# A change to a kernel

A Trainium2 kernel in Tile for eight cores. Each change is traced through the code before it is run; then its result is given, and at the end why.

## The inputs

From the reference program:

~~~python
kernel_name = 'mk_prb_d1_jaxref_r8_a4035f'
~~~

The reference program's inputs, by name, type and shape, before any split over the cores:

~~~text
L0_attn_hidden_states: bfloat16 [16, 256, 128]
L0_attn_Wq: bfloat16 [128, 128]
L0_attn_bq: bfloat16 [128]
L0_attn_Wk: bfloat16 [128, 128]
L0_attn_bk: bfloat16 [128]
L0_attn_Wv: bfloat16 [128, 128]
L0_attn_bv: bfloat16 [128]
L0_ffn_norm1_w: bfloat16 [128]
L0_ffn_norm2_w: bfloat16 [128]
L0_ffn_Wq: bfloat16 [128, 128]
L0_ffn_Wdkv: bfloat16 [64, 128]
L0_ffn_Wuk: bfloat16 [128, 64]
L0_ffn_Wuv: bfloat16 [128, 64]
L0_ffn_Wo: bfloat16 [128, 128]
L0_ffn_ln_g: bfloat16 [64]
L0_ffn_ln_b: bfloat16 [64]
L0_ffn_gate_w: bfloat16 [4, 128]
L0_ffn_gate_b: bfloat16 [4]
L0_ffn_W1: bfloat16 [4, 512, 128]
L0_ffn_b1: bfloat16 [4, 512]
L0_ffn_W2: bfloat16 [4, 128, 512]
L0_ffn_b2: bfloat16 [4, 128]
~~~

## The kernel

This version passes the check below.

~~~python
import ml_dtypes
import numpy as np
from concourse import bass, mybir
from concourse.libnrt import (
    CoreAddress,
    get_dma_mask_from_physical,
    logical_to_physical_core_id,
)
F32 = mybir.dt.float32
BF16 = mybir.dt.bfloat16
ACT = mybir.ActivationFunctionType
ALU = mybir.AluOpType
AX = mybir.AxisListType
ENG = mybir.EngineType
SAFE = 70.0
def input_shard_spec():
    return {"L0_attn_hidden_states": (("core_a", "core_b", "hbm"), None, None)}
def _consts():
    p = np.arange(128)
    ident = np.eye(128)
    rot = np.zeros((128, 128))
    for h in range(16):
        for d in range(4):
            rot[8 * h + d + 4, 8 * h + d] = -1.0
            rot[8 * h + d, 8 * h + d + 4] = 1.0
    jm = np.zeros((128, 4))
    jm[p, (p // 8) % 4] = 1.0
    ho = np.zeros((128, 16))
    ho[p, p // 8] = 1.0
    a = np.concatenate([ident, rot, jm, ho, np.ones((128, 1))], axis=1)
    freq = 1.0 / 10000.0 ** ((p % 4) / 4.0)
    ang = freq[:, None] * np.arange(256)[None, :]
    avg = np.zeros((128, 128))
    avg[p, p // 2] = 0.25
    row0 = np.zeros((128, 128))
    row0[0] = 1.0
    b = np.concatenate([np.cos(ang), np.sin(ang), avg, row0], axis=1)
    key = np.arange(256)[None, None, :]
    qry = 2 * p[:, None, None] + np.arange(2)[None, :, None]
    c = np.where(key <= qry, 0.0, -1e30).reshape(128, 512)
    return [t.astype(ml_dtypes.bfloat16) for t in (a, b, c)]
def kernel(tc, ins, outs):
    nc = tc.nc
    I = {k.replace("L0_", ""): v for k, v in ins.items()}
    out = outs[0]
    x_in = I["attn_hidden_states"]
    ca_np, cb_np, cc_np = _consts()
    ca_d = nc.inline_tensor(ca_np)
    cb_d = nc.inline_tensor(cb_np)
    cc_d = nc.inline_tensor(cc_np)
    v, s, g_, t_ = nc.vector, nc.scalar, nc.gpsimd, nc.tensor
    with (
        tc.sbuf_pool(name="sb", bufs=1) as sb,
        tc.psum_pool(name="psS", bufs=2) as psS,
        tc.psum_pool(name="psO", bufs=1) as psO,
        tc.psum_pool(name="psA", bufs=3) as psA,
    ):
        def T(shape, dt, name):
            return sb.tile(shape, dt, name=name)
        def R(shape, dt, name, bufs=2):
            return sb.tile(shape, dt, name=name, tag=name, bufs=bufs)
        def PA(shape, dt=F32):
            return psA.tile(shape, dt, name="pa", tag="pa")
        def PO(shape=(128, 2, 16, 9)):
            return psO.tile(list(shape), F32, name="po", tag="po")
        def PSS(shape, dt=F32):
            return psS.tile(shape, dt, name="S", tag="S")
        x = T([128, 4, 128], BF16, "x")
        nc.sync.dma_start(
            out=x[:].rearrange("p (b a) d -> p b (a d)", a=2), in_=x_in.rearrange("b (p a) d -> p b (a d)", a=2)
        )
        ca = T([128, ca_np.shape[1]], BF16, "ca")
        s.dma_start(out=ca[:], in_=ca_d[:, :])
        ident, IR = ca[:, 0:128], ca[:, 0:256]
        jmask, hones, one1 = ca[:, 256:260], ca[:, 260:276], ca[:, 276:277]
        cols = T([128, 4], BF16, "cols")
        def column(eng, k, nm, n=128):
            eng.dma_start(out=cols[0:n, k : k + 1], in_=I[nm].rearrange("(p o) -> p o", o=1))
        column(nc.sync, 0, "ffn_norm1_w")
        wdkv = T([64, 128], BF16, "wdkv")
        nc.sync.dma_start(out=wdkv[:], in_=I["ffn_Wdkv"][:, :])
        wq_f = T([128, 128], BF16, "wq_f")
        s.dma_start(out=wq_f[:], in_=I["ffn_Wq"][:, :])
        mhalf = T([128, 4], F32, "mhalf")
        v.memset(mhalf[:], -0.5)
        warm = T([128, 1], F32, "warm")
        s.activation(warm[:], mhalf[:, 0:1], ACT.Exp)
        cb = T([128, cb_np.shape[1]], BF16, "cb")
        nc.sync.dma_start(out=cb[:], in_=cb_d[:, :])
        cs = cb[:, 0:512].rearrange("p (a t) -> p a t", a=2)
        avg, row0 = cb[:, 512:640], cb[:, 640:768]
        column(g_, 2, "ffn_ln_g", 64)
        column(g_, 3, "ffn_ln_b", 64)
        wukv = T([128, 2, 64], BF16, "wukv")
        nc.sync.dma_start(out=wukv[:, 0, :], in_=I["ffn_Wuk"][:, :])
        nc.sync.dma_start(out=wukv[:, 1, :], in_=I["ffn_Wuv"][:, :])
        gw = T([4, 128], BF16, "gw")
        nc.sync.dma_start(out=gw[:], in_=I["ffn_gate_w"][:, :])
        column(nc.sync, 1, "ffn_norm2_w")
        wo = T([128, 128], BF16, "wo")
        nc.sync.dma_start(out=wo[:], in_=I["ffn_Wo"][:, :])
        wqkv = T([128, 384], BF16, "wqkv")
        brow = T([128, 384], BF16, "brow")
        v.memset(brow[:], 0.0)
        for k, c in enumerate("qkv"):
            nc.sync.dma_start(out=wqkv[:, 128 * k : 128 * k + 128], in_=I["attn_W" + c][:, :])
        for k, c in enumerate("qkv"):
            nc.sync.dma_start(out=brow[0:1, 128 * k : 128 * k + 128], in_=I["attn_b" + c].rearrange("(o p) -> o p", o=1))
        w1T = T([128, 4, 512], BF16, "w1T")
        nc.sync.dma_start_transpose(out=w1T[:].rearrange("p e h -> p (e h)").unsqueeze(1), in_=I["ffn_W1"].rearrange("e h d -> (e h) d"))
        w2T = T([128, 4, 512], BF16, "w2T")
        nc.sync.dma_start_transpose(out=w2T[:], in_=I["ffn_W2"].rearrange("e d h -> (e d) h"))
        gb = T([128, 4], BF16, "gb")
        nc.sync.dma_start(out=gb[:], in_=I["ffn_gate_b"].rearrange("(o p) -> o p", o=1).to_broadcast([128, 4]))
        b1 = T([128, 512], BF16, "b1")
        v.memset(b1[:], 0.0)
        nc.sync.dma_start(out=b1[0:4, :], in_=I["ffn_b1"][:, :])
        b2 = T([128, 128], BF16, "b2")
        v.memset(b2[:], 0.0)
        nc.sync.dma_start(out=b2[0:4, :], in_=I["ffn_b2"][:, :])
        cm = T([128, 2, 256], BF16, "cm")
        nc.sync.dma_start(out=cm[:].rearrange("p a c -> p (a c)"), in_=cc_d[:, :])
        tie = T([128, 2, 4], F32, "tie")
        for e in range(4):
            v.memset(tie[:, :, e], 4.0 - e)
        vx = T([128, 4, 16, 9], BF16, "vx")
        g_.memset(vx[:], 1.0)
        oh16 = T([128, 2, 2, 128], BF16, "oh16")
        v.memset(oh16[:], 0.0)
        ones = T([128, 128], BF16, "ones")
        v.memset(ones[:], 1.0)
        P1z = [T([128, 2, 4, 256], BF16, f"P1z{n}") for n in range(4)]
        for n in range(4):
            if n < 2:
                v.memset(P1z[n][:, :, :, 0:128], 0.0)
        bad = T([128, 1], BF16, "bad")
        v.memset(bad[:], 0.0)
        colf = T([128, 4], F32, "colf")
        xn16 = T([128, 4, 128], BF16, "xn16")
        h116 = T([128, 4, 128], BF16, "h116")
        nmr = T([128, 4], F32, "nmr")
        hT = T([128, 512], BF16, "hT")
        xT = T([128, 512], BF16, "xT")
        xrT = T([128, 512], BF16, "xrT")
        mv = T([128, 4, 2], F32, "mv")
        ve = T([128, 2, 4], F32, "ve")
        rr = T([128, 2, 4], F32, "rr")
        rstd, rh = rr[:, 0, :], rr[:, 1, :]
        def ln_stats(b):
            s2 = slice(2 * b, 2 * b + 2)
            sts = []
            for i in (2 * b, 2 * b + 1):
                sts.append(R([128, 6], F32, "st", 4))
                v.bn_stats(sts[-1][:], x[:, i, :])
            for k, i in enumerate((2 * b, 2 * b + 1)):
                v.bn_aggr(mv[:, i, :], sts[k][:])
            v.tensor_scalar(ve[:, 1, s2], mv[:, s2, 1], 1.0 + 1e-6, 1e-11, ALU.mult, ALU.add)
            g_.tensor_tensor(rh[:, s2], ve[:, 1, s2], mhalf[:, 0:2], ALU.pow)
        def ln_rstd():
            v.tensor_scalar(ve[:, 0, :], mv[:, :, 1], 1e-5, None, ALU.add)
            g_.tensor_tensor(rstd, ve[:, 0, :], mhalf[:], ALU.pow)
        def ln_h(b):
            pt = PA([128, 256], BF16)
            for k, i in enumerate((2 * b, 2 * b + 1)):
                v.tensor_scalar(h116[:, i, :], x[:, i, :], mv[:, i, 0:1], rh[:, i : i + 1], ALU.subtract, ALU.mult)
                t_.transpose(pt[:, 128 * k : 128 * k + 128], h116[:, i, :], ident)
            dst = hT[:, 256 * b : 256 * b + 256].rearrange("p (c a) -> p a c", a=2)
            src = pt[:].rearrange("p (a c) -> p a c", a=2)
            s.copy(dst, src)
        wqT = T([128, 256], BF16, "wqT")
        wdT = T([128, 64], BF16, "wdT")
        wkvT = T([64, 384], BF16, "wkvT")
        def mla_weights_q():
            p = PA([128, 64])
            t_.matmul(p[:], wdkv[:], ident[0:64, 0:64], start=True, stop=True)
            s.activation(wdT[:], p[:], ACT.Copy, scale=colf[:, 0:1])
            p = PA([128, 256])
            t_.matmul(p[:], wq_f[:], IR, start=True, stop=True)
            s.activation(wqT[:], p[:], ACT.Copy, scale=colf[:, 0:1])
        def mla_weights_kv():
            p = PA([64, 384])
            t_.matmul(p[:, 0:256], wukv[:, 0, :], IR, start=True, stop=True)
            t_.matmul(p[:, 256:384], wukv[:, 1, :], ident, start=True, stop=True)
            s.copy(wkvT[:], p[:])
        qT = T([128, 4, 512], BF16, "qT")
        qra = T([128, 512], BF16, "qra")
        kT = T([128, 512], BF16, "kT")
        latT = T([64, 512], BF16, "latT")
        lat = T([128, 4, 64], BF16, "lat")
        mvl = T([128, 4, 2], F32, "mvl")
        rl = T([128, 4], F32, "rl")
        jmf = T([128, 4], F32, "jmf")
        pzs, pqs, pts, pvs, pks, pxs = {}, {}, {}, {}, {}, {}
        def mla_z(b):
            s2 = slice(2 * b, 2 * b + 2)
            pz = pzs[b] = PO([128, 2, 64]) if b == 0 else PA([128, 2, 64])
            for k in range(2):
                i = 2 * b + k
                t_.matmul(pz[:, k, :], hT[:, 128 * i : 128 * i + 128], wdT[:], start=True, stop=True)
        def mla_zstats(b):
            s2 = slice(2 * b, 2 * b + 2)
            pz = pzs[b]
            sts = [R([128, 6], F32, "st", 4) for k in range(2)]
            for k in range(2):
                v.bn_stats(sts[k][:], pz[:, k, :])
            for k in range(2):
                v.bn_aggr(mvl[:, 2 * b + k, :], sts[k][:])
            tm2 = R([128, 2], F32, "tm2")
            v.tensor_scalar(tm2[:], mvl[:, s2, 1], 1e-5, None, ALU.add)
            g_.tensor_tensor(rl[:, s2], tm2[:], mhalf[:, 0:2], ALU.pow)
        def mla_q(b):
            sl = slice(256 * b, 256 * b + 256)
            pq = PSS([128, 2, 256])
            for k in range(2):
                t_.matmul(pq[:, k, :], wqT[:, 128 * k : 128 * k + 128], hT[:, sl], start=True, stop=True)
            pqs[b] = pq
        def mla_qrope(b):
            sl = slice(256 * b, 256 * b + 256)
            qc = R([128, 2, 256], BF16, "qc")
            v.tensor_tensor(qc[:], pqs[b][:], cs, ALU.mult)
            v.tensor_tensor(qra[:, sl], qc[:, 0, :], qc[:, 1, :], ALU.add)
        def mla_qmask(b):
            sl = slice(256 * b, 256 * b + 256)
            for j in range(4):
                v.tensor_scalar(qT[:, j, sl], qra[:, sl], jmask[:, j : j + 1], None, ALU.mult)
        def mla_lat(b):
            sl = slice(256 * b, 256 * b + 256)
            pt = PA([64, 2, 128], BF16)
            for k in range(2):
                i = 2 * b + k
                v.tensor_scalar(lat[:, i, :], pzs[b][:, k, :], mvl[:, i, 0:1], rl[:, i : i + 1], ALU.subtract, ALU.mult)
                t_.transpose(pt[:, k, :], lat[:, i, :], ident)
            pts[b] = pt
        def mla_latT(b):
            sl = slice(256 * b, 256 * b + 256)
            pt = pts[b]
            s.activation(latT[:, sl], pt[:].rearrange("p a c -> p (a c)"), ACT.Identity, bias=colf[0:64, 3:4], scale=colf[0:64, 2:3])
        def mla_kv(b):
            s2 = slice(2 * b, 2 * b + 2)
            sl = slice(256 * b, 256 * b + 256)
            pk = PA([128, 2, 256])
            for k in range(2):
                t_.matmul(pk[:, k, :], wkvT[:, 128 * k : 128 * k + 128], latT[:, sl], start=True, stop=True)
            pv = PA([128, 2, 128])
            for k in range(2):
                i = 2 * b + k
                t_.matmul(pv[:, k, :], latT[:, 128 * i : 128 * i + 128], wkvT[:, 256:384], start=True, stop=True)
            pks[b], pvs[b] = pk, pv
        def mla_krope(b):
            sl = slice(256 * b, 256 * b + 256)
            kc = R([128, 2, 256], BF16, "qc")
            v.tensor_tensor(kc[:], pks[b][:], cs, ALU.mult)
            v.tensor_tensor(kT[:, sl], kc[:, 0, :], kc[:, 1, :], ALU.add)
        def mla_v(b):
            s2 = slice(2 * b, 2 * b + 2)
            pv = pvs[b]
            s.copy(
                vx[:, s2, :, 0:8].rearrange("p a h d -> p (a h) d"),
                pv[:].rearrange("p a (h d) -> p (a h) d", d=8),
            )
        sqk = T([128, 2, 512], BF16, "sqk")
        mqk = T([16, 2], F32, "mqk")
        flag = T([1, 1], mybir.dt.int32, "flag")
        def bound_square(n):
            src = (qra, kT)[n]
            g_.tensor_tensor(sqk[:, n, :], src[:], src[:], ALU.mult)
        def bound_max(n):
            p = PA([16, 512])
            t_.matmul(p[:], hones, sqk[:, n, :], start=True, stop=True)
            v.tensor_reduce(mqk[:, n : n + 1], p[:], AX.X, ALU.max)
        def bound_flag():
            ok = T([16, 1], F32, "ok")
            v.tensor_tensor(ok[:], mqk[:, 0:1], mqk[:, 1:2], ALU.mult)
            v.tensor_scalar(ok[:], ok[:], 8.0 * SAFE ** 2, None, ALU.is_lt)
            v.tensor_scalar(bad[0:16, :], ok[:], -1.0, 1.0, ALU.mult, ALU.add)
            p = PA([1, 1])
            t_.matmul(p[:], bad[:], one1, start=True, stop=True)
            v.tensor_copy(flag[:], p[:])
        attn = T([128, 4, 128], BF16, "attn")
        scale = float(8.0 ** -0.5)
        def normalise(b, po):
            rs = R([128, 2, 16], F32, "rs")
            v.reciprocal(rs[:], po[:, :, :, 8])
            v.tensor_tensor(
                attn[:, 2 * b : 2 * b + 2, :].rearrange("p a (h d) -> p (a h) d", d=8),
                po[:, :, :, 0:8].rearrange("p a h d -> p (a h) d"),
                rs[:].rearrange("p a h -> p (a h)").unsqueeze(2).to_broadcast([128, 32, 8]),
                ALU.mult,
            )
        def att_scores(b, n):
            c0 = 256 * b
            gp, r = n % 2, n // 2
            S = PSS([128, 2, 512])
            for gi in range(2):
                g = 2 * gp + gi
                rows = slice(32 * g, 32 * g + 32)
                if r == 0:
                    lhs, rhs = kT[rows, c0 + 128 : c0 + 256], qT[rows, :, c0 + 128 : c0 + 256]
                else:
                    lhs, rhs = kT[rows, c0 : c0 + 128], qT[rows, 2 * r - 2 : 2 * r, c0 : c0 + 256]
                t_.matmul(S[:, gi, :], lhs, rhs, start=True, stop=True, tile_position=(32 * g, 0))
            return S
        masks = []
        def att_exp(b, n, S):
            gp, r = n % 2, n // 2
            if r == 0:
                P = P1z[2 * b + gp][:].rearrange("p g j q -> p (g j) q")[:, :, 128:256]
                s.activation(P, S[:].rearrange("p g (j q) -> p (g j) q", j=4), ACT.Exp, scale=scale)
                masks.append(g_.affine_select(P, P, pattern=[[0, 8], [1, 128]], compare_op=ALU.is_ge, fill=0.0, base=0, channel_multiplier=-1))
                return None
            P = R([128, 4, 256], BF16, "P0", 4)
            s.activation(P[:].rearrange("p j q -> p (j q)"), S[:].rearrange("p g c -> p (g c)"), ACT.Exp, scale=scale)
            g_.affine_select(
                P[:, :, 0:128], P[:, :, 0:128], pattern=[[0, 4], [1, 128]],
                compare_op=ALU.is_ge, fill=0.0, base=0, channel_multiplier=-1,
            )
            return P
        def att_pv(b, n, P, po):
            gp, r = n % 2, n // 2
            for gi in range(2):
                for jj in range(2):
                    j = 2 * r - 2 + jj
                    h = 4 * (2 * gp + gi) + j
                    for k in range(2):
                        t_.matmul(po[:, k, h, :], P1z[2 * b + gp][:, gi, j, k::2], vx[:, 2 * b + 1, h, :], start=True, stop=False)
                        t_.matmul(po[:, k, h, :], P[:, 2 * gi + jj, k::2], vx[:, 2 * b, h, :], start=False, stop=True)
        def attention_max(b):
            po = PO()
            for k in range(2):
                for g in range(4):
                    rows = slice(32 * g, 32 * g + 32)
                    sc = R([128, 4, 256], F32, "sc", 1)
                    for hh in range(2):
                        S = PSS([128, 2, 256])
                        for jj in range(2):
                            t_.matmul(
                                S[:, jj, :], qT[rows, 2 * hh + jj, 256 * b + k : 256 * b + 256 : 2], kT[rows, 256 * b : 256 * b + 256],
                                start=True, stop=True, tile_position=(32 * g, 0),
                            )
                        v.scalar_tensor_tensor(
                            sc[:, 2 * hh : 2 * hh + 2], S[:], scale, cm[:, k, :].unsqueeze(1).to_broadcast([128, 2, 256]), ALU.mult, ALU.add
                        )
                    mx = R([128, 4], F32, "mx", 1)
                    v.tensor_reduce(mx[:], sc[:], AX.X, ALU.max)
                    v.tensor_tensor(sc[:], sc[:], mx[:].unsqueeze(2).to_broadcast([128, 4, 256]), ALU.subtract)
                    pe = R([128, 4, 256], BF16, "pe", 1)
                    s.activation(pe[:], sc[:], ACT.Exp)
                    pp = PA([128, 4, 2, 128], BF16)
                    for j in range(4):
                        for c in range(2):
                            t_.transpose(pp[:, j, c, :], pe[:, j, 128 * c : 128 * c + 128], ident)
                    peT = R([128, 4, 2, 128], BF16, "peT", 1)
                    v.tensor_copy(peT[:], pp[:])
                    for j in range(4):
                        h = 4 * g + j
                        for c in range(2):
                            t_.matmul(po[:, k, h, :], peT[:, j, c, :], vx[:, 2 * b + c, h, :], start=(c == 0), stop=(c == 1))
            normalise(b, po)
        eq = T([128, 4, 128], BF16, "eq")
        kn = T([128, 4, 128], BF16, "kn")
        kv = T([128, 4, 128], BF16, "kv")
        qeT = T([128, 512], BF16, "qeT")
        nmx = T([128, 4, 2], F32, "nmx")
        sm = T([128, 4, 2], F32, "sm")
        rsm = T([128, 4, 2], F32, "rsm")
        base = T([128, 4, 128], F32, "base")
        pls = {}
        def lm_x(b):
            pt = PA([128, 2, 128], BF16)
            for k in range(2):
                i = 2 * b + k
                s.activation(xn16[:, i, :], x[:, i, :], ACT.Identity, bias=nmr[:, i : i + 1], scale=rstd[:, i : i + 1])
                t_.transpose(pt[:, k, :], xn16[:, i, :], ident)
            pxs[b] = pt
        def lm_xT(b):
            pt = pxs[b]
            s.copy(xT[:, 256 * b : 256 * b + 256], pt[:].rearrange("p a c -> p (a c)"))
        def lm_proj(i):
            pl = pls[i] = PA([128, 384])
            t_.matmul(pl[:], xT[:, 128 * i : 128 * i + 128], wqkv[:], start=True, stop=False)
            t_.matmul(pl[:], row0, brow[:], start=False, stop=True)
        def lm_max(i):
            pl = pls[i]
            v.tensor_reduce(nmx[:, i, :], pl[:, 0:256].rearrange("p (a c) -> p a c", a=2), AX.X, ALU.max, negate=True)
        def lm_exp(i):
            pl = pls[i]
            s.activation(eq[:, i, :], pl[:, 0:128], ACT.Exp, bias=nmx[:, i, 0:1], accum_out=sm[:, i, 0:1])
            s.activation(kn[:, i, :], pl[:, 128:256], ACT.Exp, bias=nmx[:, i, 1:2], accum_out=sm[:, i, 1:2])
        def lm_kn(i):
            pl = pls[i]
            v.reciprocal(rsm[:, i, :], sm[:, i, :])
            v.tensor_scalar(kn[:, i, :], kn[:, i, :], rsm[:, i, 1:2], None, ALU.mult)
            v.tensor_tensor(kv[:, i, :], kn[:, i, :], pl[:, 256:384], ALU.mult)
        def landmark_b(b):
            pt = PA([128, 2, 128], BF16)
            for k in range(2):
                t_.transpose(pt[:, k, :], eq[:, 2 * b + k, :], ident)
            v.tensor_copy(qeT[:, 256 * b : 256 * b + 256], pt[:].rearrange("p a c -> p (a c)"))
            pm = PA([128, 128])
            for k in range(2):
                t_.matmul(pm[:], avg, kn[:, 2 * b + k, :], start=(k == 0), stop=(k == 1))
            klm = R([128, 128], BF16, "klm")
            v.tensor_copy(klm[:], pm[:])
            yield
            pmg = PA([128, 2, 128])
            for k in range(2):
                t_.matmul(pmg[:, 1, :], kn[:, 2 * b + k, :], kv[:, 2 * b + k, :], start=(k == 0), stop=(k == 1))
            t_.matmul(pmg[:, 0, :], klm[:], klm[:], start=True, stop=True)
            mg = R([128, 2, 128], BF16, "mg")
            s.copy(mg[:], pmg[:])
            yield
            pg = PA([128, 128])
            t_.matmul(pg[:], mg[:, 0, :], mg[:, 1, :], start=True, stop=True)
            MG = R([128, 128], BF16, "MG")
            s.copy(MG[:], pg[:])
            yield
            pl2 = PA([128, 2, 128])
            for k in range(2):
                i = 2 * b + k
                t_.matmul(pl2[:, k, :], qeT[:, 128 * i : 128 * i + 128], MG[:], start=True, stop=True)
            for k in range(2):
                i = 2 * b + k
                v.scalar_tensor_tensor(base[:, i, :], pl2[:, k, :], rsm[:, i, 0:1], x[:, i, :], ALU.mult, ALU.add)
            yield
        woX = T([128, 136], BF16, "woX")
        gwf = T([128, 4], F32, "gwf")
        gw16 = T([128, 8], BF16, "gw16")
        wgf = T([128, 4], F32, "wgf")
        sgw = T([128, 4], F32, "sgw")
        lgx = T([128, 4, 4], F32, "lgx")
        def hi_lo(dst, src):
            v.tensor_copy(dst[:, 0:4], src)
            v.tensor_tensor(dst[:, 4:8], src, dst[:, 0:4], ALU.subtract)
        def x_transpose():
            p = PSS([128, 4, 128], BF16)
            for i in range(4):
                t_.transpose(p[:, i, :], x[:, i, :], ident)
            s.copy(xrT[:], p[:].rearrange("p a c -> p (a c)"))
        def w1_scale(e):
            v.tensor_scalar(w1T[:, e, :], w1T[:, e, :], colf[:, 1:2], None, ALU.mult)
        def wo_transpose():
            p = PA([128, 128], BF16)
            t_.transpose(p[:], wo[:], ident)
            pts["wo"] = p
        def gate_weights():
            v.tensor_copy(colf[:, 1:2], cols[:, 1:2])
            p = PA([128, 4])
            t_.matmul(p[:], gw[:], ident[0:4, 0:4], start=True, stop=True)
            yield
            v.tensor_scalar(gwf[:], p[:], colf[:, 1:2], None, ALU.mult)
            hi_lo(gw16, gwf[:])
            yield
            p = PA([128, 2, 2, 4])
            t_.matmul(p[:, 0].rearrange("p a c -> p (a c)"), wo[:], gw16[:], start=True, stop=True)
            t_.matmul(p[:, 1].rearrange("p a c -> p (a c)"), ones[:], gw16[:], start=True, stop=True)
            pc = R([128, 2, 2, 4], F32, "pc")
            v.tensor_copy(pc[:], p[:])
            v.tensor_tensor(wgf[:], pc[:, 0, 0, :], pc[:, 0, 1, :], ALU.add)
            v.tensor_tensor(sgw[:], pc[:, 1, 0, :], pc[:, 1, 1, :], ALU.add)
            hi_lo(woX[:, 128:136], wgf[:])
            yield
            p = PA([128, 4, 2, 4])
            for i in range(4):
                t_.matmul(p[:, i].rearrange("p a c -> p (a c)"), xrT[:, 128 * i : 128 * i + 128], gw16[:], start=True, stop=True)
            lt = R([128, 4, 2, 4], F32, "lt")
            v.tensor_copy(lt[:], p[:])
            v.tensor_tensor(lgx[:], lt[:, :, 0, :], lt[:, :, 1, :], ALU.add)
            v.tensor_tensor(
                lt[:, :, 0, :], mv[:, :, 0].unsqueeze(2).to_broadcast([128, 4, 4]),
                sgw[:].unsqueeze(1).to_broadcast([128, 4, 4]), ALU.mult,
            )
            v.tensor_tensor(lgx[:], lgx[:], lt[:, :, 0, :], ALU.subtract)
            v.tensor_tensor(lgx[:], lgx[:], rstd.unsqueeze(2).to_broadcast([128, 4, 4]), ALU.mult)
            yield
        bs2 = T([128, 4, 128], F32, "bs2")
        osb = T([128, 4, 128], BF16, "osb")
        attnT = T([128, 512], BF16, "attnT")
        def tail(b):
            s2 = slice(2 * b, 2 * b + 2)
            pt = PA([128, 2, 128], BF16)
            for k in range(2):
                t_.transpose(pt[:, k, :], attn[:, 2 * b + k, :], ident)
            v.tensor_copy(attnT[:, 256 * b : 256 * b + 256], pt[:].rearrange("p a c -> p (a c)"))
            pw = PA([128, 2, 136]) if b == 0 else PO((128, 2, 136))
            t_.matmul(pw[:, :, 0:128], ident, xn16[:, s2, :], start=True, stop=False)
            yield
            for k in range(2):
                i = 2 * b + k
                t_.matmul(pw[:, k, 0:128], attnT[:, 128 * i : 128 * i + 128], woX[:, 0:128], start=False, stop=False)
                t_.matmul(pw[:, k, 128:136], attnT[:, 128 * i : 128 * i + 128], woX[:, 128:136], start=False, stop=(k == 1))
            yield
            ss = R([128, 2], F32, "ss")
            for k in range(2):
                sq = R([128, 128], F32, "sq", 4)
                s.activation(sq[:], pw[:, k, 0:128], ACT.Square, scale=float(128.0 ** -0.5), accum_out=ss[:, k : k + 1])
            yield
            r2 = R([128, 2], F32, "r2")
            v.tensor_scalar(ss[:], ss[:], 1e-6, None, ALU.add)
            g_.tensor_tensor(r2[:], ss[:], mhalf[:, 0:2], ALU.pow)
            lg = R([128, 2, 4], F32, "lg")
            v.tensor_tensor(lg[:], pw[:, :, 128:132], lgx[:, s2, :], ALU.add)
            v.tensor_tensor(lg[:], pw[:, :, 132:136], lg[:], ALU.add)
            yield
            lm = R([128, 2], F32, "lm")
            for k in range(2):
                v.scalar_tensor_tensor(lg[:, k, :], lg[:, k, :], r2[:, k : k + 1], gb[:], ALU.mult, ALU.add)
            x2r = R([128, 2, 128], BF16, "x2r")
            for k in range(2):
                s.activation(x2r[:, k, :], pw[:, k, 0:128], ACT.Copy, scale=r2[:, k : k + 1])
            v.tensor_reduce(lm[:], lg[:], AX.X, ALU.max)
            for k in range(2):
                v.scalar_tensor_tensor(lg[:, k, :], lg[:, k, :], lm[:, k : k + 1], tie[:, k, :], ALU.is_ge, ALU.mult)
            lt = R([128, 2], F32, "lt2")
            v.tensor_reduce(lt[:], lg[:], AX.X, ALU.max)
            oh = R([128, 2, 4], F32, "oh")
            v.tensor_tensor(oh[:], lg[:], lt[:].unsqueeze(2).to_broadcast([128, 2, 4]), ALU.is_equal)
            v.tensor_tensor(oh16[:, b, :, 0:4], lg[:], lt[:].unsqueeze(2).to_broadcast([128, 2, 4]), ALU.is_equal)
            yield
            po = PA([128, 2, 128], BF16)
            for k in range(2):
                t_.transpose(po[:, k, :], oh16[:, b, k, :], ident)
            ohT = R([128, 256], BF16, "ohT")
            s.copy(ohT[:], po[:].rearrange("p a c -> p (a c)"))
            yield
            xmT = R([128, 4, 2, 128], BF16, "xmT")
            xms = [R([128, 4, 128], BF16, "xm", 4) for k in range(2)]
            for k in range(2):
                for e in range(4):
                    if k == 0 or e < 2:
                        v.tensor_scalar(xms[k][:, e, :], x2r[:, k, :], oh[:, k, e : e + 1], None, ALU.mult)
                    else:
                        s.activation(xms[k][:, e, :], x2r[:, k, :], ACT.Copy, scale=oh[:, k, e : e + 1])
            for k in range(2):
                pxm = PA([128, 4, 128], BF16)
                for e in range(4):
                    t_.transpose(pxm[:, e, :], xms[k][:, e, :], ident)
                (v.tensor_copy if k == 0 else s.copy)(xmT[:, :, k, :], pxm[:])
            yield
            hsb = R([128, 4, 256], BF16, "hsb")
            for j in range(4):
                H = PSS([128, 256])
                for e in range(4):
                    t_.matmul(H[:], w1T[:, e, 128 * j : 128 * j + 128], xmT[:, e].rearrange("p k c -> p (k c)"), start=(e == 0), stop=False)
                t_.matmul(H[:], b1[:, 128 * j : 128 * j + 128], ohT[:], start=False, stop=True)
                s.activation(hsb[:, j, :], H[:], ACT.Relu)
                yield
            for k in range(2):
                t_.matmul(pw[:, k, 0:128], ohT[:, 128 * k : 128 * k + 128], b2[:], start=False, stop=True, skip_group_check=True)
            v.tensor_tensor(bs2[:, s2, :], base[:, s2, :], pw[:, :, 0:128], ALU.add)
            yield
            pys = []
            for k in range(2):
                i = 2 * b + k
                py = PA([128, 4, 128])
                for j in range(4):
                    t_.matmul(py[:], hsb[:, j, 128 * k : 128 * k + 128], w2T[:, j], start=(j == 0), stop=(j == 3))
                pys.append(py)
                yield
            for k, e in ((0, 0), (0, 1), (0, 2), (1, 0), (0, 3), (1, 1), (1, 2), (1, 3)):
                i = 2 * b + k
                dst = bs2[:, i, :] if e < 3 else osb[:, i, :]
                v.scalar_tensor_tensor(dst, pys[k][:, e, :], oh[:, k, e : e + 1], bs2[:, i, :], ALU.mult, ALU.add)
            yield
        recv = T([128, 8, 4, 128], BF16, "recv")
        ov = out.rearrange("(r b) (p a) d -> r p b (a d)", b=2, a=2)
        def step(gen, n=1):
            for _ in range(n):
                next(gen, None)
        def run(gen):
            for _ in gen:
                pass
        with tc.manual_schedule(engines={ENG.PE, ENG.Activation, ENG.DVE, ENG.Pool}):
            gw_, lb0, lb1 = gate_weights(), landmark_b(0), landmark_b(1)
            t0, t1 = tail(0), tail(1)
            ln_stats(0)
            ln_stats(1)
            v.tensor_copy(colf[:, 0:1], cols[:, 0:1])
            ln_rstd()
            x_transpose()
            mla_weights_q()
            ln_h(0)
            ln_h(1)
            mla_z(0)
            mla_q(0)
            mla_z(1)
            mla_weights_kv()
            mla_zstats(0)
            v.scalar_tensor_tensor(nmr[:], mv[:, :, 0], -1.0, rstd, ALU.mult, ALU.mult)
            mla_zstats(1)
            for n in (2, 3):
                g_.memset(P1z[n][:, :, :, 0:128], 0.0)
            v.tensor_copy(colf[0:64, 2:4], cols[0:64, 2:4])
            mla_lat(0)
            lm_x(0)
            mla_latT(0)
            lm_xT(0)
            mla_kv(0)
            mla_qrope(0)
            mla_q(1)
            lm_x(1)
            mla_v(0)
            mla_qmask(0)
            wo_transpose()
            lm_xT(1)
            s.copy(woX[:, 0:128], pts["wo"][:])
            mla_krope(0)
            S = {0: att_scores(0, 0)}
            mla_qrope(1)
            S[1] = att_scores(0, 1)
            step(gw_)
            lm_proj(0)
            mla_lat(1)
            step(gw_)
            lm_max(0)
            P = {0: att_exp(0, 0, S[0])}
            def before(n):
                if n == 0:
                    mla_qmask(1)
                    step(gw_)
                elif n == 1:
                    bound_square(0)
                    mla_latT(1)
                    lm_exp(0)
                elif n == 2:
                    lm_exp(1)
                elif n == 3:
                    bound_square(1)
                elif n == 4:
                    lm_exp(2)
                elif n == 5:
                    lm_exp(3)
                elif n == 9:
                    step(t0)
                elif n == 10:
                    step(t0, 2)
            def after(n):
                if n == 0:
                    lm_proj(1)
                    lm_max(1)
                elif n == 1:
                    mla_kv(1)
                    lm_kn(0)
                elif n == 2:
                    mla_krope(1)
                    lm_proj(2)
                    lm_kn(1)
                elif n == 3:
                    lm_max(2)
                    mla_v(1)
                    lm_proj(3)
                    w1_scale(0)
                    w1_scale(1)
                elif n == 4:
                    lm_max(3)
                    w1_scale(2)
                    w1_scale(3)
                    lm_kn(2)
                    step(gw_)
                elif n == 5:
                    lm_kn(3)
                elif n == 8:
                    step(t0)
                    step(lb0)
            po = {}
            for n in range(12):
                if n:
                    P[n] = att_exp(n // 6, n % 6, S[n])
                before(n)
                if n + 2 < 12:
                    S[n + 2] = att_scores((n + 2) // 6, (n + 2) % 6)
                m = n - 1
                if m % 6 == 2:
                    po[m // 6] = PO()
                if m >= 0 and m % 6 >= 2:
                    att_pv(m // 6, m % 6, P[m], po[m // 6])
                if m % 6 == 5 and m > 0:
                    normalise(m // 6, po[m // 6])
                after(n)
            step(t0)
            step(lb0)
            att_pv(1, 5, P[11], po[1])
            step(t0, 2)
            normalise(1, po[1])
            step(t1)
            step(t0)
            step(lb0)
            step(t1)
            step(lb1)
            step(t1, 2)
            step(t0)
            step(lb0)
            step(t0)
            step(t1)
            step(t0)
            step(lb1)
            step(t1, 2)
            step(t0)
            bound_max(0)
            bound_max(1)
            step(t0)
            step(lb1)
            step(t0)
            step(lb1)
            step(t1)
            bound_flag()
            run(t0)
            run(t1)
            unsafe = nc.values_load(
                flag[0:1, 0:1], engines=[ENG.PE, ENG.Activation, ENG.DVE, ENG.Pool], min_val=0, max_val=16
            )
        with tc.If(unsafe != 0, preferred_fallthrough_block=False):
            for b in range(2):
                attention_max(b)
                run(tail(b))
        tc.hold_ready_signals([list(range(8))], behind=masks[1].ins)
        with tc.collective(replica_groups=[list(range(8))], shared_outs=[recv[:]], sems=1) as cc:
            for arm in tc.SwitchCoreId([ENG.Pool, ENG.SP, ENG.Activation], n=128):
                rank = arm.logical % 8
                chip0 = arm.logical - rank
                if rank:
                    dst = logical_to_physical_core_id(chip0, arm.node_id_4)
                    ca_ = CoreAddress.from_physical(dst)
                    cc.remote_dma(
                        recv[:, rank, :, :], osb[:], remote_sem=cc.sems[0],
                        pid=ca_.pnc, routing_id=ca_.rid,
                        dma_engine_mask=get_dma_mask_from_physical(arm.pa.phys, dst),
                    )
                else:
                    cc.wait_entry_barrier(synchronizes=[recv[:]])
                    total = 0
                    for r in range(1, 8):
                        src = logical_to_physical_core_id(chip0 + r, arm.node_id_4)
                        total += bin(get_dma_mask_from_physical(src, arm.pa.phys)).count("1")
                    nc.sync.dma_start(out=ov[0], in_=osb[:].rearrange("p (b a) d -> p b (a d)", a=2))
                    cc.wait_inc(cc.sems[0], total, acquire=[recv[:]])
                    rv = recv[:].rearrange("p r (b a) d -> p r b (a d)", a=2)
                    for eng, lo, hi in ((nc.sync, 1, 4), (nc.scalar, 4, 8)):
                        for b in range(2):
                            eng.dma_start(out=ov[lo:hi, :, b].rearrange("r p f -> p r f"), in_=rv[:, lo:hi, b])
~~~

## The check

Each version is built for the chip and then run in the instruction-level simulator with its race detector on. The run must end, and the outputs must be finite and agree with the reference within bounds. A version can fail by a data race, a semaphore race, a deadlock, NaN or inf, wrong values, a read of memory that it has not written, or a refusal by the build. The simulator fills memory that was never written with NaN and refuses most reads of bytes that still belong to an earlier tile. Tile gives a tile its slot at its first write; tiles of one tag take their slots in the order in which the code first writes them, while other ready work may be reordered; a deadlock over slots is found when the kernel is built.

## Change 1, to the kernel above

~~~diff
--- before.py
+++ after.py
@@ -264,18 +264,20 @@
         def bound_square(n):
             src = (qra, kT)[n]
             g_.tensor_tensor(sqk[:, n, :], src[:], src[:], ALU.mult)
-        def bound_max(n):
-            p = PA([16, 512])
-            t_.matmul(p[:], hones, sqk[:, n, :], start=True, stop=True)
-            v.tensor_reduce(mqk[:, n : n + 1], p[:], AX.X, ALU.max)
+        def bound_sum():
+            pb = pts["bound"] = PSS([16, 2, 512])
+            for n in range(2):
+                t_.matmul(pb[:, n, :], hones, sqk[:, n, :], start=True, stop=True)
+        def bound_max():
+            for n in range(2):
+                v.tensor_reduce(mqk[:, n : n + 1], pts["bound"][:, n, :], AX.X, ALU.max)
         def bound_flag():
             ok = T([16, 1], F32, "ok")
             v.tensor_tensor(ok[:], mqk[:, 0:1], mqk[:, 1:2], ALU.mult)
             v.tensor_scalar(ok[:], ok[:], 8.0 * SAFE ** 2, None, ALU.is_lt)
             v.tensor_scalar(bad[0:16, :], ok[:], -1.0, 1.0, ALU.mult, ALU.add)
-            p = PA([1, 1])
+            p = pts["flag"] = PA([1, 1])
             t_.matmul(p[:], bad[:], one1, start=True, stop=True)
-            v.tensor_copy(flag[:], p[:])
         attn = T([128, 4, 128], BF16, "attn")
         scale = float(8.0 ** -0.5)
         def normalise(b, po):
@@ -536,6 +538,10 @@
                     t_.transpose(pxm[:, e, :], xms[k][:, e, :], ident)
                 (v.tensor_copy if k == 0 else s.copy)(xmT[:, :, k, :], pxm[:])
             yield
+            for k in range(2):
+                t_.matmul(pw[:, k, 0:128], ohT[:, 128 * k : 128 * k + 128], b2[:], start=False, stop=True, skip_group_check=True)
+            v.tensor_tensor(bs2[:, s2, :], base[:, s2, :], pw[:, :, 0:128], ALU.add)
+            yield
             hsb = R([128, 4, 256], BF16, "hsb")
             for j in range(4):
                 H = PSS([128, 256])
@@ -544,10 +550,6 @@
                 t_.matmul(H[:], b1[:, 128 * j : 128 * j + 128], ohT[:], start=False, stop=True)
                 s.activation(hsb[:, j, :], H[:], ACT.Relu)
                 yield
-            for k in range(2):
-                t_.matmul(pw[:, k, 0:128], ohT[:, 128 * k : 128 * k + 128], b2[:], start=False, stop=True, skip_group_check=True)
-            v.tensor_tensor(bs2[:, s2, :], base[:, s2, :], pw[:, :, 0:128], ALU.add)
-            yield
             pys = []
             for k in range(2):
                 i = 2 * b + k
@@ -679,30 +681,33 @@
             step(t0)
             step(lb0)
             att_pv(1, 5, P[11], po[1])
+            step(lb0)
             step(t0, 2)
             normalise(1, po[1])
+            step(lb0)
+            step(t0)
+            bound_sum()
             step(t1)
             step(t0)
-            step(lb0)
+            bound_max()
             step(t1)
             step(lb1)
             step(t1, 2)
             step(t0)
-            step(lb0)
+            step(t0)
+            bound_flag()
+            step(t1)
+            v.tensor_copy(flag[:], pts["flag"][:])
+            step(t0)
+            step(lb1)
+            step(t1)
             step(t0)
             step(t1)
             step(t0)
             step(lb1)
-            step(t1, 2)
-            step(t0)
-            bound_max(0)
-            bound_max(1)
-            step(t0)
-            step(lb1)
-            step(t0)
             step(lb1)
             step(t1)
-            bound_flag()
+            step(t1)
             run(t0)
             run(t1)
             unsafe = nc.values_load(
~~~

### Trace

1. The diff, in order.
 - `bound_max(n)` becomes `bound_sum()` (one `PSS([16, 2, 512])` tile, stored in `pts["bound"]`, two matmuls) and `bound_max()` (two reductions into `mqk`).
 - `bound_flag` keeps its PA tile in `pts["flag"]`; the copy to `flag` leaves the function.
 - In `tail`, the `b2` matmuls into `pw` and the `bs2` add move from after the `hsb` loop to before it.
 - The post-loop schedule is rewritten: steps of `t0`, `t1`, `lb0`, `lb1`, `bound_sum`, `bound_max`, `bound_flag` and the `flag` copy.

2. Size of the new PSS tile. Its row is 2 × 512 × 4 = 4096 B, two banks, the same as `S = PSS([128, 2, 512])`, so the tag does not grow. PSUM stays at psS 2 × 2, psO 1 (288 × 4 = 1152 B) and psA 3 × 1, eight banks in all. `pb[:, 0, :]` fills one 2048 B bank and `pb[:, 1, :]` the next, so each matmul with `start=True` writes 512 columns in its own bank. The Trainium skill's PSUM page confines the clearing by a first matmul to one bank, so the second does not touch the first. `hones` is [128,16], the output 16 partitions; the shapes agree, and each DVE reduction has one PSUM input.

3. Names and sources. `pts` is created with `pzs, pqs, pts, ...` ahead of the bound functions; its keys are 0, 1, "wo", "bound" and "flag", so nothing overwrites anything. `sqk[:, 0]` comes from `bound_square(0)` at n = 1, after both `mla_qrope` calls. `sqk[:, 1]` comes at n = 3, after `mla_krope(1)` in `after(2)`. `bound_sum` runs after the loop, so both halves exist.

4. Number of steps in each generator. In the new `tail`:
 - 1: `pt` and first write of `pw`; 2: projections; 3: squares; 4: `r2` and `lg`; 5: `x2r` and `oh`; 6: `ohT`; 7: `xmT`.
 - 8: `b2` and `bs2`; 9 to 12: `hsb` for j = 0..3; 13, 14: the two `py`; 15: final sums.
 
 `landmark_b` has 1: `qeT` and `klm`; 2: `mg`; 3: `MG`; 4: `base`.

5. Does step 8 of a tail read `base` before it is written? Before the end of the loop: `after(8)` gives t0#1 and lb0#1, `before(9)` t0#2, `before(10)` t0#3 and #4. After the loop the code gives t0#5, lb0#2, `att_pv(1,5)`, lb0#3, t0#6 and #7, `normalise(1)`, lb0#4, t0#8. So `base[:, 0:2]` is written by lb0#4 directly before t0#8 reads it.

6. The rest of the order: `bound_sum`, t1#1, t0#9, `bound_max`, t1#2, lb1#1, t1#3 and #4, t0#10, t0#11, `bound_flag`, t1#5, the flag copy, t0#12, lb1#2, t1#6, t0#13, t1#7, t0#14, lb1#3, lb1#4, t1#8, t1#9, then `run(t0)` for #15 and `run(t1)` for #10 to #15. `base[:, 2:4]` from lb1#4 precedes t1#8. This second margin is just one call wide, but it is in the right direction.

7. Can the three PA slots lock up? Live tiles in code order:
 - From t0#1, `pw` of tail 0 holds one. lb0#1 adds `pt` and `pm`, three at most.
 - lb0#2 and #3 add one each in turn; t0#7 adds two `pxm`, three in all. `pl2` of lb0#4 waits for a `pxm` copy already issued in #7.
 - t0#8 ends `pw`, earlier than before.
 - lb1#1 uses two. The flag tile is alone across t1#5, which allocates no PA tile.
 - t0#13 holds `py` 0; t1#7 adds two `pxm`: three. t0#14 takes one of theirs after its copy: `py` 0 and 1. lb1#3 `pg` makes three; lb1#4 `pl2` reuses the slot once `s.copy(MG[:], pg[:])` is done.
 - t1#8 and #9 take no PA tile. `run(t0)` frees both `py` before t1#13.
 
 Each demand beyond three waits on a reader already placed earlier in code, so no cycle forms. The long-lived `pw` does not block others if a free slot can be taken, which is what slot allocation from a free pool gives.

8. PSS and PO. The bound tile lives from `bound_sum` to `bound_max`; only H of t0#9 lies between, so two slots suffice. All S tiles were read by `att_exp` up to n = 11, ahead of it. `pw` of tail 1 is the single PO slot, first written in t1#1, after `normalise(1)` read `po[1]`; nothing else wants PO until the conditional block.

9. Does the earlier `b2` matmul spoil a read of `pw`? The readers are the squares (#3), the `lg` adds (#4) and `x2r` (#5), all in earlier steps, so the write at #8 is a tracked write after read. Its own operands `ohT` (#6) and `b2` are ready.

10. Does it accumulate? `pw` was opened with `start=True` over columns 0 to 127 of both halves, and no other first matmul touches that bank while `pw` lives. Under the `has_written` rule the Trainium skill gives, the bits remain set and `start=False` adds. The sum in `bs2` is the same three terms as before, merely taken earlier; `bs2` is next touched in #15.

11. Rotating SBUF tags: `ohT`, `xmT`, `hsb`, `x2r` and `oh` have two buffers, for one tail each; `xm` has four, two per tail. The conditional `run(tail(b))` allocates after both tails are finished, and `base` is complete by then.

12. The flag: `mqk` is written in `bound_max` before `bound_flag`; `bad` feeds the matmul; `v.tensor_copy(flag[:], pts["flag"][:])` stands before `values_load`. PSUM fp32 to SBUF int32 on VectorE is the copy used earlier, only moved. The collective lines are untouched, and `osb` is still finished by the two `run` calls.

13. Forecast. The riskiest new access is the `bs2` add reading `base` before the H matmuls; for tail 1 it is closed by the second adjacent `step(lb1)` just before `step(t1)`, and for tail 0 by `step(lb0)` after `normalise(1)`. The PA count peaks at exactly three, with each further demand behind an already issued reader. No failing place was found, so a pass is expected.

Verdict before the run: it passes the check (chance of passing: 88 in 100).

### Result

The version passed the check.

## Why change 1 passed

A near version deadlocked:

~~~text
concourse.bass_interp.DeadlockException: Deadlock detected!
Tile pa_846 (needed by I-847, InstMatmult from kernel.py::410) is waiting for a slot of tag 'pa' (without tag= or offset=, a tile's tag is its name) of pool 'psA' (bufs=3); all of that tag's slots are held by pa_560, pa_808, pa_841.
If the tiles on a line above must be live at the same time, raise bufs= for their tag or give some of them another tag.
Core 0, ins I-848, InstMatmult from kernel.py::410 deadlocked waiting for instruction I-847, InstMatmult from kernel.py::410 to start in instruction I-848
[cut]
~~~

From that version to this one (the hunks that bear on the fault; one other is left out):

~~~diff
--- before.py
+++ after.py
@@ -540,4 +539,8 @@
                 (v.tensor_copy if k == 0 else s.copy)(xmT[:, :, k, :], pxm[:])
             yield
+            for k in range(2):
+                t_.matmul(pw[:, k, 0:128], ohT[:, 128 * k : 128 * k + 128], b2[:], start=False, stop=True, skip_group_check=True)
+            v.tensor_tensor(bs2[:, s2, :], base[:, s2, :], pw[:, :, 0:128], ALU.add)
+            yield
             hsb = R([128, 4, 256], BF16, "hsb")
             for j in range(4):
@@ -556,8 +559,4 @@
                 pys.append(py)
                 yield
-            for k in range(2):
-                t_.matmul(pw[:, k, 0:128], ohT[:, 128 * k : 128 * k + 128], b2[:], start=False, stop=True, skip_group_check=True)
-            v.tensor_tensor(bs2[:, s2, :], base[:, s2, :], pw[:, :, 0:128], ALU.add)
-            yield
             for k, e in ((0, 0), (0, 1), (0, 2), (1, 0), (0, 3), (1, 1), (1, 2), (1, 3)):
                 i = 2 * b + k
@@ -683,6 +682,9 @@
             step(lb0)
             att_pv(1, 5, P[11], po[1])
+            step(lb0)
             step(t0, 2)
             normalise(1, po[1])
+            step(lb0)
+            step(t0)
             bound_sum()
             step(t1)
@@ -690,23 +692,21 @@
             bound_max()
             step(t1)
-            step(lb0)
+            step(lb1)
             step(t1, 2)
             step(t0)
+            step(t0)
             bound_flag()
+            step(t1)
+            v.tensor_copy(flag[:], pts["flag"][:])
             step(t0)
+            step(lb1)
             step(t1)
-            step(lb1)
             step(t0)
             step(t1)
             step(t0)
-            step(t1)
-            step(lb0)
-            step(t0)
+            step(lb1)
             step(lb1)
             step(t1)
-            step(lb1)
-            step(t0)
             step(t1)
-            step(lb1)
             run(t0)
             run(t1)
~~~

The weak point is the pool `psA`, tag `pa`, with three slots. In `tail(0)` the tile `pw` comes from `PA` and stays live until its last reader, `v.tensor_tensor(bs2[:, s2, :], base[:, s2, :], pw[:, :, 0:128], ALU.add)`. Here that reader runs in step 8, before the `hsb` loop and before either `py`, so the two `py` tiles leave one slot to rotate.

The near version placed the `b2` matmuls and this add after both `py` steps. Its schedule ran `step(t0)` for the second `py`, then `step(lb1)`, and the `step(t0)` releasing `pw` came only later. At that `step(lb1)`, `pmg` asked for a fourth slot.

The message fits: `pa_560` is likely `pw`, `pa_808` and `pa_841` likely the two `py`, and `pa_846` likely `pmg`. Four ids between `pa_841` and `pa_846` match the four matmuls of `py`. I-847 and I-848 share a line, as the first two of the three `pmg` matmuls do. The `b2` matmuls stood behind them in the PE order fixed by `tc.manual_schedule`.

The rule, from the message and code: under a fixed engine order, a slot must be releasable without passing an instruction that waits for it. Moving the add forward also needs `base` first, which the earlier `step(lb0)` calls provide.

On a chip. No chip run of this version is shown, and a pass in the simulator leaves that open.

The trace in hindsight. The forecast was right. Step 7 decided it: it counted the `pa` tiles through the schedule and noted that "t0#8 ends `pw`, earlier than before"; step 5 supplied the matching `base` order. Recounted: 15 steps per `tail`, 4 per `landmark_b`; `py` 0 and `py` 1 in t0#13 and t0#14, with `pg` as third tile in lb1#3; eight PSUM banks. The pass settles the slot doubt left in step 7, whose remark that the long-lived `pw` blocks nobody rested partly on how free slots are handed out. It also settles, in the simulator only, the early accumulation of step 10. The conditional `attention_max` path is not shown to have been run.

To carry over. When a change moves the last read of a long-lived tile or reorders interleaved generators under a fixed engine order, count the live tiles of its tag at every first write, and check that the reader which frees the needed slot can be issued without passing an instruction that waits for that slot.
